# A change to a kernel

A Trainium2 kernel in raw Bass. Each change is traced through the code before it is run; then its result is given, and at the end why.

## The inputs

From the reference program:

~~~python
kernel_name = 'mk_gps_d1_gnn_r8_0f00c7'
~~~

The reference program's inputs, by name, type and shape:

~~~text
x: float32 [1250, 512]
src: int32 [20000]
dst: int32 [20000]
L0_gnn_W: float32 [512, 512]
L0_gnn_b: float32 [512]
L0_mix_Wq: float32 [512, 512]
L0_mix_bq: float32 [512]
L0_mix_Wk: float32 [512, 512]
L0_mix_bk: float32 [512]
L0_mix_Wv: float32 [512, 512]
L0_mix_bv: float32 [512]
L0_mix_Wo: float32 [512, 512]
L0_mix_bo: float32 [512]
L0_ffn_Wq: float32 [512, 512]
L0_ffn_Wgate: float32 [512, 4]
L0_ffn_Wk: float32 [512, 512]
L0_ffn_Wv: float32 [512, 512]
L0_ffn_Wb: float32 [512, 8]
L0_ffn_Wa: float32 [512, 8]
L0_ffn_A_log: float32 [8]
L0_ffn_dt_bias: float32 [8]
L0_ffn_Wg: float32 [512, 512]
L0_ffn_o_norm_weight: float32 [64]
L0_ffn_Wo: float32 [512, 512]
~~~

## The kernel

This version passes the check below. Parts that the changes do not touch are left out, as marked.

~~~python
import concourse.bass as bass
from concourse import mybir
from contextlib import ExitStack
import numpy as np
N, D, H, DH = 1250, 512, 8, 64
P = 125
NT = N // P
KC = D // 128
NE = 20000
EPP = NE // P
E = 4
SLOTS = 2 * N
NCH = SLOTS // P
HH = H // 2
CW = HH * P
WB = 3
SC = 18
SW = NT * SC
PLACES = SC * 128
UC = 16
MAXR = -(-NE // PLACES)
ROUND_STEPS = 10
FILLS = 8
OW = 126
LEVELS = 6
QSEG = [(0, 418), (418, 416), (834, 416)]
G_FLOOR = -110.0
def consts():
# ... lines 29 to 38 left out
    iota = np.tile(np.arange(N, dtype=np.float16), (128, 1))
    return {"ident": np.eye(128, dtype=np.float32), "tri": np.ascontiguousarray(tri), "iota": iota}
def gps_layer(nc, d, out):
    f32, i32, f16 = mybir.dt.float32, mybir.dt.int32, mybir.dt.float16
    ALU = mybir.AluOpType
    ACT = mybir.ActivationFunctionType
    AX = mybir.AxisListType.X
    ctx = ExitStack()
    with ctx:
        def sb(name, shape, dt=f32):
            return ctx.enter_context(nc.sbuf_tensor(name, shape, dt))
        def sem(name):
            return ctx.enter_context(nc.semaphore(name))
        qkv_slots = nc.dram_tensor("qkv_slots", [SLOTS, 3 * D], f32, kind="Internal").ap()
        gb_slots = nc.dram_tensor("gb_slots", [SLOTS, 2 * H], f32, kind="Internal").ap()
        o_slots = nc.dram_tensor("o_slots", [SLOTS, D], f32, kind="Internal").ap()
        x_all = sb("x_all", [P, NT, D])
        xT = sb("xT", [128, KC, N])
        big = sb("big", [128, NT * N])
        cnt = big[0:P, :].rearrange("p (t n) -> p t n", t=NT)
        qT = big[:, 0:KC * N].rearrange("p (k n) -> p k n", k=KC)
        hs = sb("hs", [P, NT, D])
        W = sb("W", [128, 5, KC, D])
        ident = sb("ident_sb", [128, 128])
        tri = sb("tri_sb", [P, (3 + LEVELS + 1) * P])
        iota = sb("iota_sb", [128, N], f16)
        ones = sb("ones", [128, 128])
        onesq = sb("onesq", [P, P])
        zeros16 = sb("zeros16", [P, 512], f16)
        phalf = sb("phalf", [P, 16 + 64])
        b_k, b_v, b_o = (big[0:P, KC * N + n * D:KC * N + (n + 1) * D] for n in range(3))
        b_g = sb("b_g", [P, D])
        b_q = sb("b_q", [128, KC])
        onorm = sb("onorm", [P, DH])
        alog = sb("alog", [P, H])
        dtb = sb("dtb", [P, H])
        wsm = sb("wsm", [128, KC, E + 2 * H])
        ei = sb("ei", [P, 2, EPP], i32)
        ef = sb("ef", [P, 2, EPP])
        stats = sb("stats", [P, NT, 6])
        mv = sb("mv", [P, NT, 2])
        rstd = sb("rstd", [P, NT])
        xn = sb("xn", [P, 2, D])
        tA = sb("tA", [128, 2, D])
        tB = sb("tB", [128, 2, D])
        tC = sb("tC", [128, 2, D])
        rows_all = sb("rows", [128, 6 * D])
        rows = rows_all[0:P, :].rearrange("p (a n) -> p a n", a=2)
        kvbd = sb("kvbd", [128, KC, 128])
        ksbd = sb("ksbd", [128, KC, 2])
        den = sb("den", [P, 2, H])
        dinv = sb("dinv", [P, NT])
        deg = sb("deg", [P, NT])
        xTf = xT[0:P, :, :].rearrange("p k n -> p (k n)")
        over = xTf[:, 0:11 * EPP].rearrange("p (b j) -> p b j", b=11)
        binm = xTf[:, 11 * EPP:21 * EPP].rearrange("p (b j) -> p b j", b=NT)
        seen = xTf[:, 21 * EPP:31 * EPP].rearrange("p (b j) -> p b j", b=NT)
        tAf = tA[0:P, :, :].rearrange("p a n -> p (a n)")
        e_row, e_col, e_loc, e_dst, e_tile, e_rank = (tAf[:, n * EPP:(n + 1) * EPP] for n in range(6))
        e_all = tAf[:, 0:4 * EPP].rearrange("p (a j) -> p a j", a=4)
        tBf = tB[0:P, :, :].rearrange("p a n -> p (a n)")
        e_int = tBf[:, 0:EPP].bitcast(i32)
        e_q = tBf[:, EPP:2 * EPP]
        e_ok = tBf[:, 600:600 + EPP]
        s_tile = tC[:, 1, 0:4 * SC].rearrange("p (w a j) -> p w a j", w=2, a=2)
        s_cols = tBf[:, 800:800 + 4 * UC].rearrange("p (a j) -> p a j", a=4)
        cnt_pb, off_pb, tot_b = (tBf[:, 400 + 16 * n:400 + 16 * n + NT] for n in range(3))
        over_r = tBf[:, 480:480 + MAXR - 1]
        n_max, n_r = tBf[:, 500:501], tBf[:, 502:503]
        rounds = sb("rounds", [P, 1], i32)
        srt = tC[:, 0, 0:2 * SW].rearrange("p (a n) -> p a n", a=2)
        rowsf = rows_all[:, :].bitcast(f16)
        oh_row = rowsf[0:P, 0:2 * 128].rearrange("p (u n) -> p u n", u=2)
        oh_col = rowsf[0:P, 256:256 + 4 * SW].rearrange("p (u n) -> p u n", u=2)
        Wf = W[:, :, :, :].rearrange("p w k n -> p (w k n)").bitcast(f16)
        oh_src = Wf[:, 0:WB * OW].rearrange("p (u n) -> p u n", u=WB)
        oh_dst = Wf[:, WB * OW:WB * (OW + N)].rearrange("p (u n) -> p u n", u=WB)
        TCOLS = ((0, 500), (500, 500), (1000, 250))
        LE, GT, LT = tri[:, 0:P], tri[:, P:2 * P], tri[:, 2 * P:3 * P]
        def level_mask(lv):
            return tri[:, (3 + lv) * P:(4 + lv) * P]
        mask1T = level_mask(LEVELS)
        lg = sb("lg", [P, NT, E + 2 * H])
        rt = big[0:P, 20 * CW:20 * CW + 10 * NT * H].rearrange("p (a t h) -> p a t h", a=10, t=NT)
        sc = sb("sc", [P, E, NT])
        rk = sb("rk", [P, E, NT])
        sel = sb("sel", [P, E, NT])
        pos = sb("pos", [P, E, NT])
        tots = sb("tots", [P, E * NT])
        offs = sb("offs", [P, E * NT])
        one40 = sb("one40", [P, E * NT])
        fst = sb("fst", [P, E, NT])
        t4 = sb("t4", [P, 4, E, NT])
        c_pos = sb("c_pos", [P, 2, NT])
        c_w = sb("c_w", [P, 2, NT])
        c_m = sb("c_m", [P, 2, NT])
        c_f = sb("c_f", [P, 2, NT])
        c_t = sb("c_t", [P, 2, NT])
        sp_t = sb("sp_t", [P, 4, NT])
        posi = sb("posi", [P, 2, NT], i32)
        gb = sb("gb", [P, NT, 2, 2 * H])
        nrm = sb("nrm", [P, 2, 2 * H])
        gbs = sb("gbs", [P, NCH, 2 * H])
        gs = sb("gs", [P, NCH, H])
        gam = sb("gam", [P, NCH, H])
        bet = sb("bet", [P, NCH, H])
        bdec = sb("bdec", [P, NCH, H])
        gtot = sb("gtot", [128, NCH, HH])
        state = sb("state", [128, HH, 2 * DH])
        ktile, qtile, vtile = rows[:, 0, 0:D], rows[:, 0, D:2 * D], rows[:, 0, 2 * D:3 * D]
        kdec = rows[:, 1, 0:D]
        zt = rows[:, 1, D:2 * D]
        ot = rows[:, 1, 2 * D:3 * D]
        sdec = sb("sdec", [128, HH, 2 * DH])
        def cmat(n, half, parts=P):
            at = (n * 2 + half) * CW
            return big[0:parts, at:at + CW].rearrange("p (h i) -> p h i", h=HH)
        RG, BM, DT, AT, PT, TT = range(6)
        BS, RES, T0 = 9, 10, 11
        UU = T0
        def cmat16(n, half):
            at = (12 + n // 2 * 2 + half) * CW + n % 2 * CW // 2
            return big[0:P, at:at + CW // 2].bitcast(f16).rearrange("p (h i) -> p h i", h=HH)
        T16, TT16, B16, AT16 = range(4)
        ident16 = big[0:P, 24 * CW:24 * CW + 64].bitcast(f16)[:, 0:P]
        kT2 = big[:, 16 * CW:17 * CW].rearrange("p (j n) -> p j n", j=HH)
        qT2 = big[:, 17 * CW:18 * CW].rearrange("p (j n) -> p j n", j=HH)
        bank = ctx.enter_context(nc.psum_tensor("bank", [128, 8, 512], f32))
        S = {n: sem(n) for n in (
            "x_loaded", "consts_loaded", "edges_loaded", "bias_loaded", "small_loaded",
            "eps_added", "rstd_done", "xn_done", "xT_psum", "xT_done",
            "proj_psum", "proj_sum", "proj_neg", "proj_exp", "proj_done", "kv_psum", "kv_done",
            "h_psum", "h_done", "att_psum", "att_done", "attT_psum", "attT_done",
            "mix_psum", "mix_done", "mix_added", "filled", "onehots_done", "cells_done", "sort_oh", "sort_used", "sorted", "rounds_done", "off_psum", "counts_ready", "round_step", "scalars", "tile_scalars", "at16_done", "bs_raw",
            "kT_psum", "kT_done", "qT_psum", "qT_done", "ks_psum", "y_ready", "og_done", "s_psum", "state_done",
            "onehots_used", "count_done", "loops_added", "deg_psum", "deg_done",
            "dinv_done", "hs_done", "agg_psum", "agg_sum", "agg_done",
            "logit_psum", "gate_step", "gate_exp", "pos_psum", "pos_ready",
            "f_psum", "f_act", "ss_done", "rn_done", "rows_done",
            "gb_loaded", "gb_ready", "decay_psum", "decay_exp", "scal_done",
            "k_loaded", "q_loaded", "v_loaded", "kdec_done", "sdec_done",
            "o_stored", "mixed", "f_ms", "f_rs", "f_gated", "fT_psum",
            "fT_done", "y_psum", "y_done", "ln_table", "vec_step", "gb_scattered", "vec_order", "ks_dec", "db_raw", "kk_psum", "tt1_done")}
        W_loaded = [sem(f"W{i}_loaded") for i in range(5)]
        HS = {n: [sem(f"{n}{h}") for h in range(2)] for n in (
            "rg_built", "bm_built", "e_psum", "dt_done",
            "kq_psum", "at_raw", "at_done", "pt_done", "a_psum",
            "m_psum", "m_done", "t_psum", "tt_psum", "t_done", "tt_done",
            "z_psum", "z_done", "o_psum", "o_done")}
        scattered, gathered, out_stored = ([sem(f"{n}{b}") for b in range(2)] for n in ("scattered", "gathered", "out_stored"))
        block = ctx.enter_context(nc.Block())
        class Step:
            def __init__(self, eng, s, base=0):
                self.eng, self.s, self.n, self.base = eng, s, 0, base
            def __call__(self, ins):
                self.n += 1
                ins.then_inc(self.s, 1)
                self.eng.wait_ge(self.s, self.base + self.n)
        def tt3(ap):
            return ap.rearrange("p (h e) -> p h e", e=DH)
        def bc(ap, n):
            return ap.unsqueeze(2).broadcast_to([ap.shape[0], ap.shape[1], n])
        def bm(ap, n):
            return ap.unsqueeze(1).broadcast_to([ap.shape[0], n, ap.shape[1]])
        def chunk(ap, c, h):
            return ap[:, bass.ds(c, 1), :].rearrange("p a (j b) -> p b (a j)", b=2)[:, h, :]
        def half(ap, h):
            return ap.rearrange("p (j b e) -> p b j e", b=2, e=DH)[:, h]
        def diag(ap, h):
            q = slice(DH * h, DH * h + DH)
            return ap[q, :, q]
        def prior(eng, s, n):
            if not (isinstance(n, int) and n == 0):
                eng.wait_ge(s, n)
        def settled(eng):
            eng.wait_ge(S["filled"], FILLS)
        def norm_tile(pool, t):
            pool.wait_ge(S["f_ms"], t + 1)
            nc.gpsimd.tensor_tensor(nrm[:, t % 2, 0:H], nrm[:, t % 2, 0:H], phalf[:, 0:H], ALU.pow).then_inc(S["f_rs"], 1)
        def mix_out(dve, V, t):
            dve.wait_ge(S["mix_psum"], t + 1)
            V.tensor_tensor(x_all[:, t, :], bank[0:P, 6 + t % 2, :], x_all[:, t, :], ALU.add).then_inc(S["mix_done"], 1)
            dve.wait_ge(S["mix_done"], t + 1)
            V.tensor_tensor(x_all[:, t, :], x_all[:, t, :], b_o[:, :], ALU.add).then_inc(S["mix_added"], 1)
        def last_sum(dve, V, t):
            dve.wait_ge(S["y_psum"], t + 1)
            if t >= 2:
                dve.wait_ge(out_stored[t % 2], 16 * (t // 2))
            V.tensor_tensor(tC[0:P, t % 2, :], bank[0:P, 6 + t % 2, :], x_all[:, t, :], ALU.add).then_inc(S["y_done"], 1)
        @block.sync
        def _(sp):
            sp.dma_start(x_all[:, :, :], d["x"].rearrange("(t p) d -> p t d", p=P)).then_inc(S["x_loaded"], 16)
            sp.dma_start(ident[:, :], d["ident"]).then_inc(S["consts_loaded"], 16)
# ... lines 232 to 243 left out
            sp.dma_start(wsm[:, :, :], d["wsmall"].rearrange("(k p) n -> p k n", p=128)).then_inc(S["small_loaded"], 16)
            sp.wait_ge(S["counts_ready"], 1)
            for n, name in enumerate(("L0_ffn_Wq", "L0_ffn_Wk", "L0_ffn_Wv", "L0_ffn_Wg", "L0_ffn_Wo")):
                sp.dma_start(W[:, n], d[name].rearrange("(k p) n -> p k n", p=128)).then_inc(W_loaded[n], 16)
# ... lines 248 to 276 left out
        def _(pe):
# ... lines 278 to 280 left out
            def transpose_tiles(src, ready, base, psum_sem, done, banks, at=0):
                for t in range(NT):
                    pe.wait_ge(ready, base + t + 1)
                    if t >= 2 or at:
                        pe.wait_ge(done, at + t - 1)
                    for k in range(KC):
                        last = nc.tensor.transpose(bank[:, banks + t % 2, k * P:(k + 1) * P],
                                                   src(t)[:, k * 128:(k + 1) * 128], ident[0:P, 0:P])
                    last.then_inc(psum_sem, 1)
            def project(dst, t, w):
                for k in range(KC):
                    last = mm(dst, xT[:, k, t * P:(t + 1) * P], W[:, w, k, :], start=(k == 0), stop=(k == KC - 1))
                return last
# ... lines 294 to 300 left out
            def kv_sums(t):
                pe.wait_ge(S["proj_done"], t + 1)
                pe.wait_ge(S["vec_step"], t + 1)
                for c in range(KC):
                    mm(bank[:, 4, c * 128:(c + 1) * 128], tC[0:P, t % 2, c * 128:(c + 1) * 128],
                       xn[:, t % 2, c * 128:(c + 1) * 128], start=False, stop=True, skip_group_check=True)
                for c in range(KC):
                    last = mm(bank[:, 5, c:c + 1], tC[0:P, t % 2, c * 128:(c + 1) * 128], ones[0:P, 0:1],
                              start=False, stop=True, skip_group_check=True)
                last.then_inc(S["kv_psum"], 1)
# ... lines 311 to 336 left out
                project(bank[0:P, 2 + t % 2, :], t, 4).then_inc(S["h_psum"], 1)
            pe.wait_ge(S["kv_done"], 4)
            pe.wait_ge(S["proj_done"], unit)
            pe.wait_ge(W_loaded[3], 16)
            for t in range(NT):
                b = t % 2
                if t >= 2:
                    pe.wait_ge(S["att_done"], t - 1)
                for c in range(KC):
                    mm(bank[0:P, b, c * 128:(c + 1) * 128], qT[:, c, t * P:(t + 1) * P], kvbd[:, c, :], start=True, stop=True)
                if t == 0:
                    pe.wait_ge(S["h_done"], NT)
                for c in range(KC):
                    last = mm(bank[0:P, 2 + b, 2 * c:2 * c + 2], qT[:, c, t * P:(t + 1) * P], ksbd[:, c, :], start=True, stop=True)
                last.then_inc(S["att_psum"], 1)
                pe.wait_ge(S["att_done"], t + 1)
                if t >= 2:
                    pe.wait_ge(S["attT_done"], t - 1)
                for k in range(KC):
                    last = nc.tensor.transpose(bank[:, 4 + b, k * P:(k + 1) * P], tA[0:P, b, k * 128:(k + 1) * 128], ident[0:P, 0:P])
                last.then_inc(S["attT_psum"], 1)
                pe.wait_ge(S["attT_done"], t + 1)
                if t >= 2:
                    pe.wait_ge(S["mix_done"], t - 1)
                for k in range(KC):
                    last = mm(bank[0:P, 6 + b, :], tB[:, b, k * P:(k + 1) * P], W[:, 3, k, :], start=(k == 0), stop=(k == KC - 1))
                last.then_inc(S["mix_psum"], 1)
            pe.wait_ge(S["mix_done"], NT)
            pe.wait_ge(S["cells_done"], 1)
            mm(bank[0:P, 6, 0:NT], LT, cnt_pb, start=True, stop=True)
            mm(bank[0:P, 6, 64:64 + NT], onesq[:, :], cnt_pb, start=True, stop=True).then_inc(S["off_psum"], 1)
            def count_round(r):
                mm(bank[:, 5, :], zeros16[:, 0:128], zeros16[:, :], start=True, stop=True)
                with pe.Fori(0, EPP // UC) as i:
                    for u in range(UC):
                        pe.wait_ge(S["sort_oh"], i * UC + (r * EPP + u + 1))
                        mm(bank[:, 5, 0:2 * SW], oh_row[:, u % 2, :], oh_col[:, u % 2, :], start=False, stop=True,
                           skip_group_check=True).then_inc(S["sort_used"], 1)
                with pe.Fori(0, NT // 2) as i:
                    for p in range(2):
                        pe.wait_ge(S["count_done"], i * 2 + (r * NT + p + 1))
                        for j in range(SC):
                            pe.wait_ge(S["onehots_done"], i * (2 * SC) + (r * NT * SC + p * SC + j + 1))
                            for k, (t0, n) in enumerate(TCOLS):
                                last = mm(bank[0:P, 3 * p + k, 0:n], oh_src[:, j % WB, 0:P], oh_dst[:, j % WB, t0:t0 + n],
                                          start=(j == 0), stop=(j == SC - 1))
                            last.then_inc(S["onehots_used"], 1)
            for s, n in ((S["sort_used"], 2), (S["onehots_used"], WB), (S["count_done"], 2)):
                for _ in range(n):
                    mm(bank[:, 7, 0:128], zeros16[:, 0:128], zeros16[:, 0:128], start=True, stop=True).then_inc(s, 1)
            count_round(0)
            pe.wait_ge(S["rounds_done"], 1)
            n_rounds = pe.value_load(rounds[0:1, 0:1], min_val=1, max_val=MAXR)
            with pe.If(n_rounds > 1):
                with pe.Fori(1, n_rounds) as r:
                    pe.wait_ge(S["count_done"], r * NT + 2)
                    count_round(r)
            pe.wait_ge(S["loops_added"], NT)
            for t in range(NT):
                for s in range(NT):
                    last = mm(bank[0:P, 6, t:t + 1], cnt[:, s, t * P:(t + 1) * P], ones[0:P, 0:1], start=(s == 0), stop=(s == NT - 1))
            last.then_inc(S["deg_psum"], 1)
            pe.wait_ge(S["hs_done"], NT)
            for t in range(NT):
                if t >= 2:
                    pe.wait_ge(S["agg_sum"], t - 1)
                for s in range(NT):
                    last = mm(bank[0:P, t % 2, :], cnt[:, s, t * P:(t + 1) * P], hs[:, s, :], start=(s == 0), stop=(s == NT - 1))
                last.then_inc(S["agg_psum"], 1)
            transpose_tiles(lambda t: xn[:, t % 2, :], S["xn_done"], NT, S["xT_psum"], S["xT_done"], 6, at=NT)
            pe.wait_ge(S["xT_done"], 2 * NT)
            pe.wait_ge(S["small_loaded"], 64)
            pe.wait_ge(S["agg_sum"], NT)
            for t in range(NT):
                n = E + 2 * H
                for k in range(KC):
                    last = mm(bank[0:P, 0, t * n:(t + 1) * n], xT[:, k, t * P:(t + 1) * P], wsm[:, k, :],
                              start=(k == 0), stop=(k == KC - 1))
            last.then_inc(S["logit_psum"], 1)
            pe.wait_ge(S["gate_step"], 1)
            mm(bank[0:P, 1, 0:E * NT], LT, sel[:, :, :].rearrange("p e t -> p (e t)"), start=True, stop=True)
            mm(bank[0:P, 1, 64:64 + E * NT], onesq[:, :], sel[:, :, :].rearrange("p e t -> p (e t)"),
               start=True, stop=True).then_inc(S["pos_psum"], 1)
            for w in range(4):
                pe.wait_ge(W_loaded[w], 32)
            for t in range(NT):
                for w in range(4):
                    if t:
                        pe.wait_ge(S["f_act"], 4 * (t - 1) + w + 1)
                    project(bank[0:P, 2 + w, :], t, w).then_inc(S["f_psum"], 1)
            pe.wait_ge(S["gb_ready"], 1)
            g2 = gs[:, :, :].rearrange("p c h -> p (c h)")
            mm(bank[0:P, 6, 0:NCH * H], LE, g2, start=True, stop=True)
            mm(bank[0:P, 6, 160:160 + NCH * H], GT, g2, start=True, stop=True)
            mm(bank[:, 6, 320:320 + NCH * H], ones[0:P, :], g2, start=True, stop=True).then_inc(S["decay_psum"], 1)
            pe.wait_ge(S["decay_exp"], 1)
            pe.wait_ge(S["f_act"], 4 * NT)
            def exponents(n):
                for h in range(2):
                    pe.wait_ge(HS["rg_built"][h], n + 1)
                    mm(bank[0:P, h, 0:CW], GT, cmat(RG, h).rearrange("p h i -> p (h i)"), start=True, stop=True).then_inc(HS["e_psum"][h], 1)
            def feature_major(n):
                settled(pe)
                prior(pe, S["og_done"], n)
                prior(pe, S["y_ready"], n)
                pe.wait_ge(S["k_loaded"], n * 16 + 16)
                for j in range(HH):
                    last = nc.tensor.transpose(bank[:, 4, j * P:(j + 1) * P], ktile[:, j * 128:(j + 1) * 128], ident[0:P, 0:P])
                last.then_inc(S["kT_psum"], 1)
                settled(pe)
                pe.wait_ge(S["q_loaded"], n * 16 + 16)
                for j in range(HH):
                    last = nc.tensor.transpose(bank[:, 5, j * P:(j + 1) * P], qtile[:, j * 128:(j + 1) * 128], ident[0:P, 0:P])
                last.then_inc(S["qT_psum"], 1)
            def chunk_step(c, more=True):
                pe.wait_ge(S["kT_done"], c + 1)
                pe.wait_ge(S["qT_done"], c + 1)
                for h in range(2):
                    for j in range(HH):
# ... lines 456 to 561 left out
        def _(act):
            A = nc.scalar.activation
            def copy_tiles(at, base):
                for t in range(NT):
                    act.wait_ge(S["xT_psum"], base + t + 1)
                    A(xT[:, :, t * P:(t + 1) * P], bank[:, 6 + t % 2, 0:KC * P].rearrange("p (k n) -> p k n", k=KC),
                      ACT.Copy).then_inc(S["xT_done"], 1)
# ... lines 569 to 579 left out
            for t in range(NT):
                act.wait_ge(S["attT_psum"], t + 1)
                if t >= 2:
                    act.wait_ge(S["mix_psum"], t - 1)
                A(tB[:, t % 2, 0:KC * P], bank[:, 4 + t % 2, 0:KC * P], ACT.Copy).then_inc(S["attT_done"], 1)
            for t in range(NT):
                act.wait_ge(S["onehots_used"], WB + (t + 1) * SC)
                for k, (t0, n) in enumerate(TCOLS):
                    last = A(cnt[:, t, t0:t0 + n], bank[0:P, 3 * (t % 2) + k, 0:n], ACT.Copy)
                last.then_inc(S["count_done"], 1)
            copy_tiles(NT, NT)
            act.wait_ge(S["gate_exp"], 1)
# ... lines 592 to 613 left out
            def decays(n):
                for h in range(2):
                    act.wait_ge(HS["e_psum"][h], n + 1)
                    prior(act, HS["pt_done"][h], n)
                    A(cmat(DT, h).rearrange("p h i -> p (h i)"), bank[0:P, h, 0:CW], ACT.Exp).then_inc(HS["dt_done"][h], 1)
            def feature_major(n):
                flat = lambda a: a.rearrange("p j n -> p (j n)")
                act.wait_ge(S["kT_psum"], n + 1)
                prior(act, S["ks_psum"], n)
                A(flat(kT2), bank[:, 4, 0:CW], ACT.Copy).then_inc(S["kT_done"], 1)
                act.wait_ge(S["qT_psum"], n + 1)
                A(flat(qT2), bank[:, 5, 0:CW], ACT.Copy).then_inc(S["qT_done"], 1)
            def chunk_step(c, more=True):
                for lv in range(1, LEVELS):
                    for h in range(2):
                        act.wait_ge(HS["t_psum"][h], c * (LEVELS - 1) + lv)
                        A(cmat(T0, h) if lv == LEVELS - 1 else cmat16(T16, h),
                          bank[0:P, h, 0:CW].rearrange("p (h i) -> p h i", h=HH), ACT.Copy).then_inc(HS["t_done"][h], 1)
                        act.wait_ge(HS["tt_psum"][h], c * (LEVELS + 1) + lv)
                        A(cmat(TT, h) if lv == LEVELS - 1 else cmat16(TT16, h),
                          bank[0:P, 2 + h, 0:CW].rearrange("p (h i) -> p h i", h=HH), ACT.Copy).then_inc(HS["tt_done"][h], 1)
                if more:
                    decays(c + 1)
                for h in range(2):
                    act.wait_ge(HS["z_psum"][h], c + 1)
                    prior(act, HS["o_psum"][h], c)
                    A(half(zt, h), tt3(bank[0:P, 6 + h, 0:HH * DH]), ACT.Copy).then_inc(HS["z_done"][h], 1)
                if more:
                    feature_major(c + 1)
            decays(0)
            feature_major(0)
            chunk_step(0)
            with act.Fori(1, NCH - 1) as c:
                chunk_step(c)
            chunk_step(NCH - 1, more=False)
            for t in range(NT):
                act.wait_ge(S["fT_psum"], t + 1)
                if t >= 2:
                    act.wait_ge(S["y_psum"], t - 1)
                A(qT[:, t % 2, 0:KC * P], bank[:, 4 + t % 2, 0:KC * P], ACT.Copy).then_inc(S["fT_done"], 1)
        @block.gpsimd
        def _(pool):
            G = nc.gpsimd
            for buf, value in ((ones, 1.0), (onesq, 1.0), (one40, 1.0), (zeros16, 0.0), (phalf, -0.5),
                               (kvbd, 0.0), (ksbd, 0.0), (state, 0.0)):
                G.memset(buf[tuple(slice(None) for _ in buf.shape)], value).then_inc(S["filled"], 1)
            pool.wait_ge(S["filled"], FILLS)
            def rstd_of(n):
                pool.wait_ge(S["eps_added"], n)
                G.tensor_tensor(rstd[:, :], mv[:, :, 1], phalf[:, 0:NT], ALU.pow).then_inc(S["rstd_done"], 1)
            rstd_of(1)
            for u in range(NT):
                pool.wait_ge(S["proj_sum"], u + 1)
                if u >= 2:
                    pool.wait_ge(S["proj_done"], u - 1)
                G.tensor_scalar(tB[0:P, u % 2, :], tA[0:P, u % 2, :], 0.0, None, ALU.min).then_inc(S["proj_neg"], 1)
            for u in range(NT, NT + KC * len(QSEG)):
                n = QSEG[(u - NT) % 3][1]
                pool.wait_ge(S["proj_sum"], u + 1)
                pool.wait_ge(S["proj_done"], u - 1)
                G.tensor_scalar(tB[:, u % 2, 0:n], tA[:, u % 2, 0:n], 0.0, None, ALU.min).then_inc(S["proj_neg"], 1)
            pool.wait_ge(S["counts_ready"], 1)
            for t in range(NT):
                v = cnt[:, t, t * P:(t + 1) * P]
                G.tensor_tensor(v, v, ident[0:P, 0:P], ALU.add).then_inc(S["loops_added"], 1)
            pool.wait_ge(S["deg_done"], 1)
            G.tensor_tensor(dinv[:, :], deg[:, :], phalf[:, 0:NT], ALU.pow).then_inc(S["dinv_done"], 1)
            rstd_of(2)
            pool.wait_ge(S["pos_ready"], 1)
            for t in range(NT):
                for c in range(2):
                    G.indirect_dma_start(gb_slots, bass.IndirectOffsetOnAxis(ap=posi[:, c, t:t + 1], axis=0),
                                         gb[:, t, c, :], None).then_inc(S["gb_scattered"], 16)
            for t in range(NT):
                pool.wait_ge(S["ss_done"], t + 1)
                G.tensor_tensor(nrm[:, t % 2, :], nrm[:, t % 2, :], phalf[:, 0:2 * H], ALU.pow).then_inc(S["rn_done"], 1)
                pool.wait_ge(S["rows_done"], t + 1)
                for c in range(2):
                    G.indirect_dma_start(qkv_slots, bass.IndirectOffsetOnAxis(ap=posi[:, c, t:t + 1], axis=0),
                                         rows[:, t % 2, :], None).then_inc(scattered[t % 2], 16)
            pool.wait_ge(S["scal_done"], 1)
            def chunk_step(c):
                for h in range(2):
                    prior(pool, HS["e_psum"][h], c)
                    G.tensor_tensor(cmat(RG, h), bc(chunk(gs, c, h), P), bm(LE, HH), ALU.mult).then_inc(HS["rg_built"][h], 1)
                for h in range(2):
                    prior(pool, HS["at_raw"][h], c)
                    G.tensor_tensor(cmat(BS, h), bc(chunk(bet, c, h), P), bm(LT, HH), ALU.mult).then_inc(HS["bm_built"][h], 1)
                for h in range(2):
                    settled(pool)
                    prior(pool, HS["pt_done"][h], c)
                    G.tensor_tensor(cmat(BM, h), bc(chunk(bet, c, h), P), bm(LE, HH), ALU.mult).then_inc(HS["bm_built"][h], 1)
                pool.wait_ge(S["k_loaded"], c * 16 + 16)
                prior(pool, S["s_psum"], c)
                G.tensor_tensor(tt3(kdec), tt3(ktile), bc(bdec[:, bass.ds(c, 1), :].rearrange("p a h -> p (a h)"), DH), ALU.mult).then_inc(S["kdec_done"], 1)
                settled(pool)
                prior(pool, S["state_done"], c * 2)
                gj = gtot[:, bass.ds(c, 1), :].rearrange("p a j -> p (a j)")
                G.tensor_tensor(sdec[:, :, :], state[:, :, :], bc(gj, 2 * DH), ALU.mult).then_inc(S["sdec_done"], 1)
                for h in range(2):
                    pool.wait_ge(S["at16_done"], c * 2 + (h + 1))
                    G.tensor_tensor(cmat16(TT16, h), cmat16(AT16, h), bm(mask1T, HH), ALU.mult).then_inc(S["tt1_done"], 1)
                for h in range(2):
                    G.tensor_tensor(cmat(AT, h), cmat(AT, h), bm(ident[0:P, 0:P], HH), ALU.add).then_inc(HS["at_done"][h], 1)
            chunk_step(0)
            with pool.Fori(1, NCH) as c:
                chunk_step(c)
            pool.wait_ge(S["o_stored"], 16 * NCH)
            for t in range(NT):
                if t >= 2:
                    pool.wait_ge(S["mixed"], t - 1)
                for c in range(2):
                    G.indirect_dma_start(rows[:, t % 2, c * D:(c + 1) * D], None, o_slots,
                                         bass.IndirectOffsetOnAxis(ap=posi[:, c, t:t + 1], axis=0)).then_inc(gathered[t % 2], 16)
                if t >= 1:
                    norm_tile(pool, t - 1)
            norm_tile(pool, NT - 1)
        @block.vector
        def _(dve):
            V = nc.vector
# ... lines 734 to 751 left out
            def finish(u, rowsn, n, dst):
                dve.wait_ge(S["proj_exp"], u + 1)
                V.scalar_tensor_tensor(dst, tA[0:rowsn, u % 2, 0:n], 0.0, tB[0:rowsn, u % 2, 0:n],
                                       ALU.max, ALU.add).then_inc(S["proj_done"], 1)
# ... lines 756 to 796 left out
            dve.wait_ge(S["attT_psum"], NT)
            dve.wait_ge(S["mix_psum"], NT)
            dve.wait_ge(S["h_psum"], 2 * NT)
            step(V.tensor_copy(ef[:, :, :], ei[:, :, :]))
# ... lines 801 to 810 left out
            step(V.tensor_tensor_scan(flat(seen), flat(over[:, 0:NT, :]), flat(binm), 0.0, ALU.mult, ALU.add))
            V.tensor_copy(cnt_pb, seen[:, :, EPP - 1]).then_inc(S["cells_done"], 1)
            dve.wait_ge(S["off_psum"], 1)
            step(V.tensor_copy(off_pb, bank[0:P, 6, 0:NT]))
            step(V.tensor_copy(tot_b, bank[0:P, 6, 64:64 + NT]))
            step(V.tensor_reduce(n_max, tot_b, AX, ALU.max))
            step(V.tensor_scalar(over_r, iota[0:P, 1:MAXR], float(PLACES), n_max, ALU.mult, ALU.is_lt))
            step(V.tensor_reduce(n_r, over_r, AX, ALU.add))
            V.tensor_scalar(rounds[:, :], n_r, 1.0, None, ALU.add).then_inc(S["rounds_done"], 1)
            step(V.tensor_tensor(seen[:, :, :], seen[:, :, :], bc(off_pb, EPP), ALU.add))
            step(V.tensor_tensor(seen[:, :, :], seen[:, :, :], binm[:, :, :], ALU.mult))
            step(V.tensor_reduce(e_rank, seen[:, :, :].rearrange("p b j -> p j b"), AX, ALU.add))
            step(V.tensor_scalar(e_rank, e_rank, -1.0, None, ALU.add))
            def count_round(r):
                s2 = Step(dve, S["round_step"], r * ROUND_STEPS)
                s2(V.tensor_copy(e_int, e_rank))
                s2(V.tensor_scalar(e_int, e_int, 7, None, ALU.arith_shift_right))
                s2(V.tensor_copy(e_q, e_int))
                s2(V.scalar_tensor_tensor(e_row, e_q, -128.0, e_rank, ALU.mult, ALU.add))
                s2(V.tensor_scalar(e_ok, e_rank, 0.0, None, ALU.is_ge))
                s2(V.scalar_tensor_tensor(e_ok, e_rank, float(PLACES), e_ok, ALU.is_lt, ALU.mult))
                s2(V.scalar_tensor_tensor(e_col, e_tile, float(SC), e_q, ALU.mult, ALU.add))
                s2(V.scalar_tensor_tensor(e_col, e_col, 1.0, e_ok, ALU.add, ALU.mult))
                s2(V.tensor_scalar(e_col, e_col, -1.0, None, ALU.add))
                V.tensor_scalar(e_rank, e_rank, float(-PLACES), None, ALU.add).then_inc(S["round_step"], 1)
                with dve.Fori(0, EPP // UC) as i:
                    settled(dve)
                    dve.wait_ge(S["round_step"], r * ROUND_STEPS + ROUND_STEPS)
                    dve.wait_ge(S["sort_used"], i * UC + (r * EPP + 2))
                    V.tensor_copy(s_cols[:, :, :], e_all[:, :, bass.ds(i * UC, UC)]).then_inc(S["scalars"], 1)
                    dve.wait_ge(S["scalars"], i + (r * (EPP // UC) + 1))
                    for u in range(UC):
                        w = u % 2
                        dve.wait_ge(S["sort_used"], i * UC + (r * EPP + u + 1))
                        V.tensor_scalar(oh_row[:, w, :], iota[0:P, 0:128], s_cols[:, 0, u:u + 1], None, ALU.is_equal)
                        for a in range(2):
                            last = V.tensor_scalar(oh_col[:, w, a * SW:(a + 1) * SW], iota[0:P, 0:SW], s_cols[:, 1, u:u + 1],
                                                   s_cols[:, 2 + a, u:u + 1], ALU.is_equal, ALU.mult)
                        last.then_inc(S["sort_oh"], 1)
                dve.wait_ge(S["sort_used"], r * EPP + (EPP + 2))
                V.tensor_scalar(srt[:, 0, :], bank[:, 5, 0:SW], -1.0, None, ALU.add).then_inc(S["sorted"], 1)
                V.tensor_copy(srt[:, 1, :], bank[:, 5, SW:2 * SW]).then_inc(S["sorted"], 1)
                with dve.Fori(0, NT // 2) as i:
                    for p in range(2):
                        settled(dve)
                        dve.wait_ge(S["sorted"], r * 2 + 2)
                        dve.wait_ge(S["onehots_used"], i * (2 * SC) + (r * NT * SC + p * SC + 1))
                        V.tensor_copy(s_tile[:, p], srt[:, :, bass.ds(i * (2 * SC) + p * SC, SC)]).then_inc(S["tile_scalars"], 1)
                        dve.wait_ge(S["tile_scalars"], i * 2 + (r * NT + p + 1))
                        for j in range(SC):
                            dve.wait_ge(S["onehots_used"], i * (2 * SC) + (r * NT * SC + p * SC + j + 1))
                            V.tensor_scalar(oh_src[:, j % WB, :], iota[:, 0:OW], s_tile[:, p, 0, j:j + 1], None, ALU.is_equal)
                            V.tensor_scalar(oh_dst[:, j % WB, :], iota[:, :], s_tile[:, p, 1, j:j + 1],
                                            None, ALU.is_equal).then_inc(S["onehots_done"], 1)
                        if not (isinstance(r, int) and r == 0):
                            settled(dve)
                            dve.wait_ge(S["onehots_used"], i * (2 * SC) + (r * NT * SC + (p + 1) * SC + WB))
                            for k, (t0, n) in enumerate(TCOLS):
                                cq = cnt[:, bass.ds(i * 2 + p, 1), t0:t0 + n].rearrange("p a n -> p (a n)")
                                last = V.tensor_tensor(cq, bank[0:P, 3 * p + k, 0:n], cq, ALU.add)
                            last.then_inc(S["count_done"], 1)
            count_round(0)
            dve.wait_ge(S["count_done"], NT + 2)
            dve.wait_ge(S["rounds_done"], 1)
            n_rounds = dve.value_load(rounds[0:1, 0:1], min_val=1, max_val=MAXR)
            with dve.If(n_rounds > 1):
                with dve.Fori(1, n_rounds) as r:
                    count_round(r)
            V.tensor_copy(n_r, n_max).then_inc(S["counts_ready"], 1)
            dve.wait_ge(S["deg_psum"], 1)
            V.tensor_copy(deg[:, :], bank[0:P, 6, 0:NT]).then_inc(S["deg_done"], 1)
            dve.wait_ge(S["dinv_done"], 1)
            for t in range(NT):
                if t == 0:
                    dve.wait_ge(S["h_done"], NT)
                V.tensor_scalar(hs[:, t, :], hs[:, t, :], dinv[:, t:t + 1], None, ALU.mult).then_inc(S["hs_done"], 1)
            for t in range(NT):
                b = t % 2
                dve.wait_ge(S["agg_psum"], t + 1)
                V.scalar_tensor_tensor(tA[0:P, b, :], bank[0:P, b, :], dinv[:, t:t + 1], b_g[:, :],
                                       ALU.mult, ALU.add).then_inc(S["agg_sum"], 1)
                dve.wait_ge(S["agg_sum"], t + 1)
                V.scalar_tensor_tensor(x_all[:, t, :], tA[0:P, b, :], 0.0, x_all[:, t, :],
                                       ALU.max, ALU.add).then_inc(S["agg_done"], 1)
            layer_norm(1, 0)
            dve.wait_ge(S["logit_psum"], 1)
            step(V.tensor_copy(lg[:, :, :], bank[0:P, 0, 0:NT * 20].rearrange("p (t n) -> p t n", t=NT)))
            step(V.tensor_reduce(sp_t[:, 0, :], lg[:, :, 0:E], AX, ALU.max))
            step(V.tensor_tensor(rt[:, 0, :, 0:E], lg[:, :, 0:E], bc(sp_t[:, 0, :], E), ALU.subtract))
            step(V.tensor_scalar(rt[:, 1, :, :], lg[:, :, E:E + H], -1.0, None, ALU.mult))
            step(V.tensor_tensor(rt[:, 5, :, :], lg[:, :, E + H:E + 2 * H], bm(dtb[:, :], NT), ALU.add))
            step(V.tensor_scalar(rt[:, 6, :, :], rt[:, 5, :, :], -1.0, None, ALU.mult))
            V.tensor_tensor(rt[:, 2, :, :], rt[:, 5, :, :], rt[:, 6, :, :], ALU.min).then_inc(S["gate_exp"], 1)
            dve.wait_ge(S["ln_table"], 4)
            V.tensor_scalar(rt[:, 3, :, :], rt[:, 2, :, :], 1.0, None, ALU.add).then_inc(S["gate_exp"], 1)
            dve.wait_ge(S["gate_exp"], 2)
            step(V.tensor_scalar(rt[:, 6, :, :], rt[:, 3, :, :], -1.0, None, ALU.add))
            step(V.tensor_tensor(rt[:, 6, :, :], rt[:, 2, :, :], rt[:, 6, :, :], ALU.subtract))
            step(V.reciprocal(rt[:, 7, :, :], rt[:, 3, :, :]))
            step(V.tensor_tensor(rt[:, 6, :, :], rt[:, 6, :, :], rt[:, 7, :, :], ALU.mult))
            dve.wait_ge(S["ln_table"], 5)
            step(V.tensor_tensor(rt[:, 6, :, :], rt[:, 6, :, :], rt[:, 4, :, :], ALU.add))
            step(V.scalar_tensor_tensor(rt[:, 6, :, :], rt[:, 5, :, :], 0.0, rt[:, 6, :, :], ALU.max, ALU.add))
            step(V.tensor_tensor(rt[:, 6, :, :], rt[:, 6, :, :], bm(rt[:, 9, 0, :], NT), ALU.mult))
            step(V.tensor_scalar(rt[:, 6, :, :], rt[:, 6, :, :], -1.0, G_FLOOR, ALU.mult, ALU.max))
            step(V.tensor_scalar(rt[:, 1, :, :], rt[:, 1, :, :], 1.0, None, ALU.add))
            step(V.reciprocal(rt[:, 8, :, :], rt[:, 1, :, :]))
            step(V.tensor_reduce(sp_t[:, 1, :], rt[:, 0, :, 0:E], AX, ALU.add))
            step(V.reciprocal(sp_t[:, 2, :], sp_t[:, 1, :]))
            step(V.tensor_tensor(sc[:, :, :], rt[:, 0, :, 0:E].rearrange("p t e -> p e t"), bm(sp_t[:, 2, :], E), ALU.mult))
            step(V.memset(rk[:, :, :], 0.0))
            for a in range(E):
                for b in range(a + 1, E):
                    step(V.tensor_tensor(t4[:, 0, 0, :], sc[:, a, :], sc[:, b, :], ALU.is_ge))
                    step(V.tensor_tensor(rk[:, b, :], rk[:, b, :], t4[:, 0, 0, :], ALU.add))
                    step(V.scalar_tensor_tensor(rk[:, a, :], rk[:, a, :], 1.0, t4[:, 0, 0, :], ALU.add, ALU.subtract))
            V.tensor_scalar(sel[:, :, :], rk[:, :, :], 1.5, None, ALU.is_lt).then_inc(S["gate_step"], 1)
            dve.wait_ge(S["gate_step"], 1)
            dve.wait_ge(S["pos_psum"], 1)
            step(V.tensor_copy(tots[:, :], bank[0:P, 1, 64:64 + E * NT]))
            step(V.tensor_tensor_scan(offs[:, :], one40[:, :], tots[:, :], 0.0, ALU.mult, ALU.add))
            step(V.tensor_tensor(offs[:, :], offs[:, :], tots[:, :], ALU.subtract))
            pf = pos[:, :, :].rearrange("p e t -> p (e t)")
            step(V.tensor_tensor(pf, bank[0:P, 1, 0:E * NT], offs[:, :], ALU.add))
            of = offs[:, :].rearrange("p (e t) -> p e t", e=E)[:, :, 0:1].broadcast_to([P, E, NT])
            step(V.tensor_tensor(fst[:, :, :], pos[:, :, :], of, ALU.is_equal))
            for c in range(2):
                step(V.tensor_scalar(t4[:, 0], rk[:, :, :], float(c), None, ALU.is_equal))
# ... lines 939 to 973 left out
            def decay_beta(n):
                for h in range(2):
                    dve.wait_ge(HS["dt_done"][h], n + 1)
                    dve.wait_ge(HS["bm_built"][h], n * 2 + 1)
                    V.tensor_tensor(cmat(BS, h), cmat(DT, h), cmat(BS, h), ALU.mult).then_inc(S["bs_raw"], 1)
                for h in range(2):
                    dve.wait_ge(S["bs_raw"], n * 2 + (h + 1))
                    dve.wait_ge(HS["bm_built"][h], n * 2 + 2)
                    V.tensor_tensor(cmat(DT, h), cmat(DT, h), cmat(BM, h), ALU.mult).then_inc(S["db_raw"], 1)
# ... lines 983 to 1058 left out
_SHARED = ("x", "src", "dst")
def kernel(**inputs):
# ... lines 1061 to 1070 left out
    for name, v in a.items():
        v = np.ascontiguousarray(v)
        arrays["in_" + name] = v
        d[name] = nc.dram_tensor("in_" + name, v.shape, mybir.dt.from_np(v.dtype), kind="ExternalInput").ap()
    out = nc.dram_tensor("out_0", (N, D), mybir.dt.float32, kind="ExternalOutput").ap()
# ... lines 1076 to 1079 left out
~~~

## The check

Each version is built for the chip and then run in the instruction-level simulator with its race detector on. The run must end, and the outputs must be finite and agree with the reference within bounds. A version can fail by a data race, a semaphore race, a deadlock, NaN or inf, wrong values, a read of memory that it has not written, or a refusal by the build. The simulator fills memory that was never written with NaN and refuses most reads of bytes that still belong to an earlier tile.

## Change 1, to the kernel above

~~~diff
--- before.py
+++ after.py
@@ -113,6 +113,7 @@
         Wf = W[:, :, :, :].rearrange("p w k n -> p (w k n)").bitcast(f16)
         oh_src = Wf[:, 0:WB * OW].rearrange("p (u n) -> p u n", u=WB)
         oh_dst = Wf[:, WB * OW:WB * (OW + N)].rearrange("p (u n) -> p u n", u=WB)
+        csum = W[0:P, 3, :, :].rearrange("p k n -> p (k n)")[:, 0:N]
         TCOLS = ((0, 500), (500, 500), (1000, 250))
         LE, GT, LT = tri[:, 0:P], tri[:, P:2 * P], tri[:, 2 * P:3 * P]
         def level_mask(lv):
@@ -171,7 +172,7 @@
             "h_psum", "h_done", "att_psum", "att_done", "attT_psum", "attT_done",
             "mix_psum", "mix_done", "mix_added", "filled", "onehots_done", "cells_done", "sort_oh", "sort_used", "sorted", "rounds_done", "off_psum", "counts_ready", "round_step", "scalars", "tile_scalars", "at16_done", "bs_raw",
             "kT_psum", "kT_done", "qT_psum", "qT_done", "ks_psum", "y_ready", "og_done", "s_psum", "state_done",
-            "onehots_used", "count_done", "loops_added", "deg_psum", "deg_done",
+            "onehots_used", "count_done", "loops_added", "deg_psum", "deg_done", "sums_done", "count_seen",
             "dinv_done", "hs_done", "agg_psum", "agg_sum", "agg_done",
             "logit_psum", "gate_step", "gate_exp", "pos_psum", "pos_ready",
             "f_psum", "f_act", "ss_done", "rn_done", "rows_done",
@@ -391,11 +392,11 @@
                 with pe.Fori(1, n_rounds) as r:
                     pe.wait_ge(S["count_done"], r * NT + 2)
                     count_round(r)
+            pe.wait_ge(S["counts_ready"], 1)
+            for t in range(NT):
+                last = mm(bank[0:P, 6, t:t + 1], csum[:, t * P:(t + 1) * P], ones[0:P, 0:1], start=True, stop=True)
+            last.then_inc(S["deg_psum"], 1)
             pe.wait_ge(S["loops_added"], NT)
-            for t in range(NT):
-                for s in range(NT):
-                    last = mm(bank[0:P, 6, t:t + 1], cnt[:, s, t * P:(t + 1) * P], ones[0:P, 0:1], start=(s == 0), stop=(s == NT - 1))
-            last.then_inc(S["deg_psum"], 1)
             pe.wait_ge(S["hs_done"], NT)
             for t in range(NT):
                 if t >= 2:
@@ -672,6 +673,13 @@
                 pool.wait_ge(S["proj_sum"], u + 1)
                 pool.wait_ge(S["proj_done"], u - 1)
                 G.tensor_scalar(tB[:, u % 2, 0:n], tA[:, u % 2, 0:n], 0.0, None, ALU.min).then_inc(S["proj_neg"], 1)
+            pool.wait_ge(S["mix_psum"], NT)
+            pool.wait_ge(S["count_done"], 2 + 1)
+            G.memset(csum, 1.0).then_inc(S["sums_done"], 1)
+            for t in range(NT):
+                pool.wait_ge(S["count_done"], 2 + t + 1)
+                pool.wait_ge(S["sums_done"], t + 1)
+                G.tensor_tensor(csum, csum, cnt[:, t, :], ALU.add).then_inc(S["sums_done"], 1)
             pool.wait_ge(S["counts_ready"], 1)
             for t in range(NT):
                 v = cnt[:, t, t * P:(t + 1) * P]
@@ -867,10 +875,12 @@
                             dve.wait_ge(S["onehots_used"], i * (2 * SC) + (r * NT * SC + (p + 1) * SC + WB))
                             for k, (t0, n) in enumerate(TCOLS):
                                 cq = cnt[:, bass.ds(i * 2 + p, 1), t0:t0 + n].rearrange("p a n -> p (a n)")
+                                V.tensor_tensor(csum[:, t0:t0 + n], bank[0:P, 3 * p + k, 0:n], csum[:, t0:t0 + n], ALU.add)
                                 last = V.tensor_tensor(cq, bank[0:P, 3 * p + k, 0:n], cq, ALU.add)
                             last.then_inc(S["count_done"], 1)
             count_round(0)
             dve.wait_ge(S["count_done"], NT + 2)
+            dve.wait_ge(S["sums_done"], NT + 1)
             dve.wait_ge(S["rounds_done"], 1)
             n_rounds = dve.value_load(rounds[0:1, 0:1], min_val=1, max_val=MAXR)
             with dve.If(n_rounds > 1):
~~~

### Trace

1. The diff, in order.
 - `csum` is a new view of W slot 3: partitions 0..124, first N=1250 fp32.
 - Semaphores `sums_done` and `count_seen` are added.
 - PE: deg matmuls (bank 6, columns 0..9) now read `csum` after `counts_ready` and no longer wait for `loops_added`; that wait now stands after them.
 - Pool: new waits on `mix_psum` and `count_done`, a memset of `csum` to 1.0, and ten adds of `cnt[:, t, :]`.
 - DVE: in rounds after the first, one more `tensor_tensor` per TCOLS piece into `csum`.
 - DVE: a wait `sums_done >= NT + 1` after round 0.

2. Does `csum` overlap the one-hots? W is 5 × 2048 fp32 per partition. `oh_src` and `oh_dst` end at WB*(OW+N) = 3*1376 = 4128 f16 = 2064 fp32. `csum` covers fp32 6144..7393. They are disjoint, and 1250 fits in slot 3's 2048.

3. Is the old W slot 3 still being read when Pool clears it? Its printed reader is the mix matmul `mm(bank[0:P, 6 + b, :], tB[...], W[:, 3, k, :], ...)`, with `last.then_inc(S["mix_psum"], 1)`. Pool has `pool.wait_ge(S["mix_psum"], NT)`, so all ten tiles are finished. The earlier load into slot 3 was awaited by PE through `W_loaded[3] >= 16` before those matmuls. The memset is ordered.

4. Pool's adds, by hand. `count_done` starts with two PE increments; then ACT adds one per tile after `last = A(cnt[:, t, ...])`.
 - t=0: waits `count_done >= 3` (tile 0 copied) and `sums_done >= 1` (memset complete).
 - t=5: waits 8 and 6; tile 5 is copied, and the previous add is complete.
 - t=9: waits 12 and 10, then raises `sums_done` to 11.
 ACT copies t+1 while Pool reads t: different columns of `cnt`. The three ACT copies per tile run on a strict FIFO, and the last carries the increment. Both inputs and the output are fp32 in SBUF, legal for GpSimd. The PE increments precede `count_round(0)`, so they cannot stand in for an ACT increment.

5. Can the new waits lock? DVE waits for `sums_done >= 11` after `count_done >= 12`; Pool needs only `mix_psum` and those same counts. Pool's next wait is `counts_ready`, which DVE raises later. PE reaches `count_done` 12 without Pool. No cycle. Later rounds write `cnt` only past that DVE wait, so Pool never reads a tile that DVE is updating.

6. DVE in later rounds. For tile t it does a read-modify-write of the same `csum` columns that tile t-1 wrote. The wait between is `onehots_used` for tile t. PE's own wait for tile t is `count_done >= r*NT + t + 1`, which counts the two initial increments, so it demands only tile t-2's update. Is tile t-1's `csum` write complete when tile t reads it? No printed wait says so, and the Trainium skill's VectorE page says that the DRAIN does not make a same-engine read-after-write safe. This is a possible fault, but it needs `n_rounds > 1`. A round holds PLACES = 2304 edges per tile against a mean of 2000; the input's spread is not printed, so it may never run.

7. The PE read. `pe.wait_ge(S["counts_ready"], 1)`, then ten matmuls with `csum[:, t * P:(t + 1) * P]` as the stationary operand. Pool's ten adds are behind `sums_done >= 11`, which DVE waited for before raising `counts_ready`, so the data are written. Who writes these bytes next? SP has:
 `sp.wait_ge(S["counts_ready"], 1)`
 `sp.dma_start(W[:, n], d[name]...).then_inc(W_loaded[n], 16)` for n = 0..4.
 n=3 is `L0_ffn_Wg` into `W[:, 3]`, all 128 partitions and all 2048 columns, so it covers `csum` entirely.

8. Does anything hold that DMA until PE has read? SP's one wait before the loop is `counts_ready >= 1`, the very value that releases PE. The loop is printed whole, with no wait on `deg_psum` or anything after it. PE raises `deg_psum` only after its reads, and SP never waits for it there. Both engines start from one increment, and the matmul read and the DMA write have no edge either way. In the old code this was sound: the deg matmuls read `cnt` in `big`, and the one-hots' last PE reads lay before `counts_ready`. Now slot 3 has a reader after the release. The three loads ahead of n=3 give no order, only likely time; the five transfers share the same engines. This is an unordered read and write on every run, whatever the number of rounds.

9. Are the values right, race aside? Formerly Pool added `ident` to each diagonal block of `cnt`, so a column summed over all source rows gained exactly 1. Now `G.memset(csum, 1.0)` puts 1 in each of the 125 partitions, and `mm(..., csum[:, ...], ones[0:P, 0:1])` sums over those 125. Column n gives indegree + 125 where indegree + 1 is wanted. With a mean indegree of 20000/1250 = 16, deg is near 141 in place of 17, and `dinv` about 0.35 of its value. It enters `hs` and `agg` twice, so the graph branch shrinks to about an eighth before `b_g` is added. That is a certain second fault, finite, since deg stays positive.

10. The moved `loops_added` wait. The agg matmuls read `cnt` after `loops_added >= NT` and `hs_done`, so they still see the loops. Pool's loop adds no longer meet the deg matmuls in memory. Deg matmuls write bank 6; DVE's last reads there (`off_pb`, `tot_b`) precede `counts_ready`, and the warm-up matmuls use bank 7. DVE reads deg behind `deg_psum`. `count_seen` is never used, and two more semaphores leave the printed names below the 256 on the core, of which some are reserved.

11. Weighing. Two faults are certain. The constant 1.0 in 125 partitions would show as wrong values, but only when outputs are compared at the end. The `W[:, 3]` load against PE's `csum` read is unordered on every schedule and is met during the run by the race detector. The later-round `csum` update is a third fault, conditional on input. Nothing printed makes the build refuse. The forecast is a data race on W slot 3 between the SP DMA and the PE deg matmuls.

Verdict before the run: it fails with a data race (chance of passing: 2 in 100).

### Result

The version failed with a data race.

~~~text
RaceCondition: Single-core race (core 0)
WRITE(W) without proper synchronization with prior op READ(W) which is PE instruction #1161, but this WRITE is only synchronized with PE instructions through #1160. The current op is SDMA packets on HWDGE queue of SP (qSPDynamicHW) engines 0,1,2,3,4,5,6,7,8,9,10,11,12,13,14,15 (#23 on engine 0).
Prior Instruction I-1493 :  PE Matmult wait:S[counts_ready]>=1 out=[dt.float32@bank_set+3072:[[4096, 125], [1, 1]]] in=[dt.float32@ones_set:[[128, 125], [1, 1]], dt.float32@W_set+6144:[[10240, 125], [1, 125]]] start_tensor_calc=True stop_tensor_calc=True tile_size=(128, 128) tile_position=(0, 0) 
Current Instruction I-76 :  SP DMACopy out=[dt.float32@W_set+6144:[[10240, 128], [512, 4], [1, 512]]] in=[dt.float32@in_L0_ffn_Wg_set:[[512, 128], [65536, 4], [1, 512]]] queue=qSPDynamicHW mode=Copy oob_is_err=True cce_op=AluOpType.bypass single_packet=False ant_dge_precooked=True  update:S[W3_loaded]+=16
~~~

## Trying a fix

Steps 7 and 8 found it: I-76, the `L0_ffn_Wg` write at W+6144, lacks an edge after I-1493, PE #1161, the t=0 `csum` read into bank+3072. Both follow `counts_ready`; only slot 3 needs `deg_psum`. Step 9's 125 surplus and step 6's unwaited `csum` update are mended too.

~~~diff
--- before.py
+++ after.py
@@ -246,4 +246,6 @@
             sp.wait_ge(S["counts_ready"], 1)
             for n, name in enumerate(("L0_ffn_Wq", "L0_ffn_Wk", "L0_ffn_Wv", "L0_ffn_Wg", "L0_ffn_Wo")):
+                if n == 3:
+                    sp.wait_ge(S["deg_psum"], 1)
                 sp.dma_start(W[:, n], d[name].rearrange("(k p) n -> p k n", p=128)).then_inc(W_loaded[n], 16)
             sp.wait_ge(S["gb_scattered"], 16 * 2 * NT)
@@ -676,5 +678,5 @@
             pool.wait_ge(S["mix_psum"], NT)
             pool.wait_ge(S["count_done"], 2 + 1)
-            G.memset(csum, 1.0).then_inc(S["sums_done"], 1)
+            G.memset(csum, 0.0).then_inc(S["sums_done"], 1)
             for t in range(NT):
                 pool.wait_ge(S["count_done"], 2 + t + 1)
@@ -874,4 +876,5 @@
                             settled(dve)
                             dve.wait_ge(S["onehots_used"], i * (2 * SC) + (r * NT * SC + (p + 1) * SC + WB))
+                            dve.wait_ge(S["count_done"], i * 2 + (r * NT + p + 2))
                             for k, (t0, n) in enumerate(TCOLS):
                                 cq = cnt[:, bass.ds(i * 2 + p, 1), t0:t0 + n].rearrange("p a n -> p (a n)")
@@ -889,5 +892,5 @@
             V.tensor_copy(n_r, n_max).then_inc(S["counts_ready"], 1)
             dve.wait_ge(S["deg_psum"], 1)
-            V.tensor_copy(deg[:, :], bank[0:P, 6, 0:NT]).then_inc(S["deg_done"], 1)
+            V.tensor_scalar(deg[:, :], bank[0:P, 6, 0:NT], 1.0, None, ALU.add).then_inc(S["deg_done"], 1)
             dve.wait_ge(S["dinv_done"], 1)
             for t in range(NT):
~~~

`deg_psum` rises on the last `csum` read, so the slot 3 write follows all ten; PE needs nothing from that load before, so no cycle forms. Zeroed sums plus one on the [P, NT] result give indegree + 1. Before tile t of round r, `count_done` holds 2 + r*NT + t, exactly what the new DVE wait asks. The remaining risk is one more register-valued wait in the loop body and the left-out lines; it weighs little. Chance of passing: 88 in 100.

The patched version passed the check.

The run confirms that the slot 3 order removes the reported race; the patched version was not run on a chip. The patch cures the fault. It gives up any overlap of the degree matmuls with the loads of slots 3 and 4. "step 6's unwaited `csum` update" is false: `tile_scalars` already orders it, so the `count_done` wait is redundant. No run tested that wait or the `deg` correction alone. `count_seen` stays unused.

## Why change 1 failed

One increment that releases both a reader and the writer that replaces its data gives no order between the two. In the passing kernel the degree matmuls read `cnt`, in `big`, so the old contents of W had no reader after that release.

The Trainium skill's architecture overview calls unsynchronised access to the same memory a real hazard, so a chip could read gate weights as counts.

The trace in hindsight. The forecast was right, and steps 7 and 8 decided it. Step 6 is false where it says that no printed wait covers tile t-1's `csum` write, and so is step 11 where it counts that as a third fault. DVE issues the `s_tile` copy of tile t after those adds, in a strict FIFO, and waits for that copy through `tile_scalars` before it updates `csum` again.

Step 9's fault is absent from the patched version, which clears `csum` to 0.0 and adds 1.0 once in `deg`. The failing run stopped at the race and does not show what that fault does to the outputs. SP lines left out before the printed wait do not order the slot 3 write after PE's read: the report has this WRITE synchronized with PE only through #1160.

To carry over. When a new buffer is laid over a weight slot, list every later DMA into that slot and check that something orders it after the new reader finishes; the increment that releases the reader does not.
